# Recurrence pipeline rework: fp16 high-part chain run three steps ahead, fused state matmuls, and rescheduled block seeding and input projection

A Trainium2 kernel in raw Bass, reviewed for correctness before it was run.

## The reference

~~~python
import numpy as np
import jax
import jax.numpy as jnp
def _softmax(x, axis=-1):
    return jax.nn.softmax(x, axis=axis)
def _gelu(x):
    return jax.nn.gelu(x, approximate=True)
def _silu(x):
    return jax.nn.silu(x)
def _sigmoid(x):
    return jax.nn.sigmoid(x)
def _layernorm(x, axis=-1, eps=1e-05):
    m = jnp.mean(x, axis=axis, keepdims=True)
    v = jnp.var(x, axis=axis, keepdims=True)
    return (x - m) / jnp.sqrt(v + eps)
def _scatter_add(tgt, idx, src, axis=0):
    return tgt.at[idx].add(src)
def _segment_sum(src, seg, n):
    return jax.ops.segment_sum(src, seg, n)
kernel_name = 'mk_adaln_ffn_d1_seqx_r4_4a0a41'
def setup_inputs(seed: int=0):
    np.random.seed(seed)
    _w = jnp.asarray
    def _rec_inputs():
        import jax
        import jax.numpy as jnp
        _rk = jax.random.key(seed)
        x = -7.109e-05 + 0.9999 * jax.random.normal(jax.random.fold_in(_rk, 1), (2, 1024, 256), jnp.float32)
        _lenS = 1024 - jax.random.randint(jax.random.fold_in(_rk, 7), (2,), 0, max(1, 1024 // 4) + 1, jnp.int32)
        _lenS2 = 1024 - jax.random.randint(jax.random.fold_in(_rk, 8), (2,), 0, max(1, 1024 // 4) + 1, jnp.int32)
        cond_1024 = 0.00191187 + 0.999416 * jax.random.normal(jax.random.fold_in(_rk, 11), (2, 256), jnp.float32)
        return (x, cond_1024)
    x, cond_1024 = _rec_inputs()
    def _L0_cond_setup():
        import jax, jax.numpy as jnp
        import numpy as np
        N, T, D, H = (64, 64, 256, 256)
        key = jax.random.key(seed)
        k1, k2, k3, k4 = jax.random.split(key, 4)
        x = jax.random.normal(k1, (N, T, D), dtype=jnp.float32)
        h0 = jax.random.normal(k2, (N, H), dtype=jnp.float32)
        Wx = jax.random.normal(k3, (D, H), dtype=jnp.float32) / jnp.sqrt(jnp.float32(D))
        Wh = jax.random.normal(k4, (H, H), dtype=jnp.float32) / jnp.sqrt(jnp.float32(H))
        b = jnp.zeros((H,), dtype=jnp.float32)
        return {'x': x, 'h0': h0, 'Wx': Wx, 'Wh': Wh, 'b': b}
    _L0_cond_all = _L0_cond_setup()
    _L0_cond_in = {k: v for k, v in _L0_cond_all.items() if k in ('Wx', 'Wh', 'b')}
    del _L0_cond_all
    def _L0_ffn_setup():
        import jax, jax.numpy as jnp
        import numpy as np
        B, S, H = (2, 512, 256)
        E, I, K = (8, 1024, 2)
        def _moe_forward(x, gate_w, wg, wu, wd):
            b, s, h = x.shape
            x_flat = x.reshape(-1, h)
            logits = x_flat @ gate_w.T
            top_v, top_i = jax.lax.top_k(logits, K)
            probs = jax.nn.softmax(top_v.astype(jnp.float32), axis=-1).astype(logits.dtype)
            one_hot = jax.nn.one_hot(top_i, E, dtype=probs.dtype)
            combine = jnp.einsum('tk,tke->et', probs, one_hot)
            def body(acc, ws):
                wge, wue, wde, we = ws
                hidden = jax.nn.silu(x_flat @ wge.T) * (x_flat @ wue.T)
                return (acc + we[:, None] * (hidden @ wde.T), None)
            out, _ = jax.lax.scan(body, jnp.zeros_like(x_flat), (wg, wu, wd, combine))
            return out.reshape(b, s, h)
        key = jax.random.key(seed)
        ks = jax.random.split(key, 5)
        scale_h = 1.0 / np.sqrt(H)
        scale_i = 1.0 / np.sqrt(I)
        x = jax.random.normal(ks[0], (B, S, H), dtype=jnp.float32)
        gate_w = jax.random.normal(ks[1], (E, H), dtype=jnp.float32) * scale_h
        wg = jax.random.normal(ks[2], (E, I, H), dtype=jnp.float32) * scale_h
        wu = jax.random.normal(ks[3], (E, I, H), dtype=jnp.float32) * scale_h
        wd = jax.random.normal(ks[4], (E, H, I), dtype=jnp.float32) * scale_i
        return {'x': x, 'gate_w': gate_w, 'wg': wg, 'wu': wu, 'wd': wd}
    _L0_ffn_all = _L0_ffn_setup()
    _L0_ffn_in = {k: v for k, v in _L0_ffn_all.items() if k in ('gate_w', 'wg', 'wu', 'wd')}
    del _L0_ffn_all
    return {'x': x, 'cond_1024': cond_1024, 'L0_cond_Wx': _L0_cond_in['Wx'], 'L0_cond_Wh': _L0_cond_in['Wh'], 'L0_cond_b': _L0_cond_in['b'], 'L0_ffn_gate_w': _L0_ffn_in['gate_w'], 'L0_ffn_wg': _L0_ffn_in['wg'], 'L0_ffn_wu': _L0_ffn_in['wu'], 'L0_ffn_wd': _L0_ffn_in['wd']}
def reference(x, cond_1024, L0_cond_Wx, L0_cond_Wh, L0_cond_b, L0_ffn_gate_w, L0_ffn_wg, L0_ffn_wu, L0_ffn_wd):
    import jax
    import jax.numpy as jnp
    def _L0_cond_ref(x, h0, Wx, Wh, b):
        import jax, jax.numpy as jnp
        import numpy as np
        N, T, D, H = (64, 64, 256, 256)
        xW = jnp.einsum('ntd,dh->nth', x, Wx) + b
        def step(prev_h, xw_t):
            next_h = jnp.tanh(xw_t + prev_h @ Wh)
            return (next_h, next_h)
        _, hs = jax.lax.scan(step, h0, jnp.swapaxes(xW, 0, 1))
        return jnp.swapaxes(hs, 0, 1)
    def _L0_ffn_ref(x, gate_w, wg, wu, wd):
        import jax, jax.numpy as jnp
        import numpy as np
        B, S, H = (2, 512, 256)
        E, I, K = (8, 1024, 2)
        def _moe_forward(x, gate_w, wg, wu, wd):
            b, s, h = x.shape
            x_flat = x.reshape(-1, h)
            logits = x_flat @ gate_w.T
            top_v, top_i = jax.lax.top_k(logits, K)
            probs = jax.nn.softmax(top_v.astype(jnp.float32), axis=-1).astype(logits.dtype)
            one_hot = jax.nn.one_hot(top_i, E, dtype=probs.dtype)
            combine = jnp.einsum('tk,tke->et', probs, one_hot)
            def body(acc, ws):
                wge, wue, wde, we = ws
                hidden = jax.nn.silu(x_flat @ wge.T) * (x_flat @ wue.T)
                return (acc + we[:, None] * (hidden @ wde.T), None)
            out, _ = jax.lax.scan(body, jnp.zeros_like(x_flat), (wg, wu, wd, combine))
            return out.reshape(b, s, h)
        return _moe_forward(x, gate_w, wg, wu, wd)
    x = x + _L0_ffn_ref(_L0_cond_ref(x, cond_1024, L0_cond_Wx, L0_cond_Wh, L0_cond_b), L0_ffn_gate_w, L0_ffn_wg, L0_ffn_wu, L0_ffn_wd)
    return x
_drawn_inputs = setup_inputs
def setup_inputs(seed=0):
    import zlib
    import numpy as np
    out = dict(_drawn_inputs(seed))
    spreads = {'L0_cond_b': (0.0, 0.1)}
    factors = {}
    for name, (base, spread) in spreads.items():
        noise = np.random.default_rng([zlib.crc32(name.encode()), seed]).standard_normal(out[name].shape)
        drawn = base * np.exp(spread * noise) if base else spread * noise
        out[name] = jnp.asarray(drawn.astype(out[name].dtype))
    for name, factor in factors.items():
        out[name] = (out[name] * factor).astype(out[name].dtype)
    return out
~~~

## The kernel before

This version passed the check below.

Parts that the change does not touch are left out, as marked.

~~~python
from contextlib import ExitStack
import concourse.bass as bass
from concourse import mybir
F32 = mybir.dt.float32
F16 = mybir.dt.float16
I32 = mybir.dt.int32
ALU = mybir.AluOpType
ACT = mybir.ActivationFunctionType
AX = mybir.AxisListType
P = 128
SCALE = 16.0
NEG = -3.0e38
PAD = 8
TURN_ROWS_AT = (3, 4)
TANH_AT, RANK_AT, X_HI_AT = 12, 14, 22
TICKS = 19
FIRST = 32
START, PERIOD, HALF_T = 208 + FIRST, 24, 12
R = 64
WIDE, WIDE_FIRST = 30, 6
FRONT_AT = range(FIRST + 25, FIRST + 121, 12)
UNITS, FIRST_UNITS, FIRST_STEPS = 14, 24, 6
SILU_AT, HI_AT = (2, 8), (5, 11)
MUL_AT, LO_AT = (4, 10), (6, 0)
YT_AT, WEIGH_AT, X_OUT_AT = 12, (15, 18), (21, 22)
Y_TURN_AT, X_TURN_AT = (13, 14), (19, 20)
SLICE_AT, TAKE_AT, SHIFT_AT, PASS_AT = (7, 8, 9, 11), 19, (13, 14), 15
ADD_AT, SCATTER_AT = (16, 22), (0, 3, 6, 9)
EXTRA = 2
LAST_SCATTERS = (-10, -6, -4, -1)
def build(nc, xT, x, h0T, wx, wh, bias, gateT, w_all, tok0, out):
    B, T, D = x.shape
    H = wh.shape[0]
    E = gateT.shape[2]
    KC = H // P
    TOK = B * T
    STEPS = P // B
    N = T + FIRST
    NBLK = -(-N // STEPS)
    WCOL = w_all.shape[2]
    INNER = WCOL // (3 * KC)
    IC = INNER // P
    HC = IC // 2
    GU = KC * 2 * INNER
    QW = HC * R
    CHUNK = 512
    NCH = E * WCOL // CHUNK
    RING = 4
    REGION = TOK + P
    ROWP = H + PAD
    RT = 22
    NPAIR = (N - START) // PERIOD
    DYN = NPAIR + EXTRA
    J = E // 2
    W = 2 * TOK // R + J
    WL = W + 1
    BIG = 1.0e6
    SEEDS = -(-STEPS // 3) * 2 * B
    assert KC == 2 and B == 2 and HC * R * 2 == 512 and (N - START) % PERIOD == 0 and START - FIRST > 2 * NCH
    assert 2 * HC * KC * 3 == 2 * HALF_T * 2 and PERIOD == 2 * HALF_T and STEPS * B == P
    assert FIRST * B == R and N - (NBLK - 1) * STEPS == FIRST
    rows_dram = nc.dram_tensor("expert_rows", (E * REGION, ROWP), F32, kind="Internal").ap()
    rows_by_expert = rows_dram.rearrange("(e s) c -> s e c", e=E)
    w_cols = w_all.rearrange("p e c -> p (e c)")
    def pair_of(n):
        return divmod(n - START, PERIOD)
    def busy_act(n):
        p, o = pair_of(n)
        if p < -1 or (p == -1 and o not in X_OUT_AT):
            return False
        return o % HALF_T in SILU_AT + HI_AT or o in X_OUT_AT + WEIGH_AT + (YT_AT,)
    def rows_at(blk):
        return [tt for tt in range(5, STEPS) if not busy_act(blk * STEPS + tt)][:4]
    def late(blk):
        return max(1, rows_at(blk)[3] + 1 - RANK_AT)
    def first(blk):
        return 0 if blk else FIRST
    def x_hi_at(blk):
        if blk == 0:
            return FIRST + 3
        return [tt for tt in range(X_HI_AT, STEPS) if not busy_act(blk * STEPS + tt)][0]
    def scatter_steps(blk):
        n = blk * STEPS + TICKS + 1 + late(blk)
        if blk == NBLK - 1:
            return [max(n, N + k) for k in LAST_SCATTERS]
        return [m for m in range(n, n + 2 * PERIOD) if (m - START) % PERIOD in SCATTER_AT][:4]
    def count_step(blk):
        return scatter_steps(blk)[0] - 1 if blk == NBLK - 1 else scatter_steps(blk)[3] - 3
    def scattered(groups):
        return 64 * groups - 32 * (groups > 0) - 32 * (groups == NBLK)
    def pieces(blk):
        return (2, 3) if blk == 1 else (0, 1) if blk == NBLK else (0, 1, 2, 3)
    def slice_step(p):
        return START + (p - 1) * PERIOD + SLICE_AT[0]
    def counted(p):
        n = slice_step(p)
        return sum(count_step(blk) < n for blk in range(1, NBLK))
    with ExitStack() as ctx:
        def sb(name, shape, dt):
            return ctx.enter_context(nc.sbuf_tensor(name, shape, dt))
        def ps(name, shape, dt):
            return ctx.enter_context(nc.psum_tensor(name, shape, dt))
        def sem(name):
            return ctx.enter_context(nc.semaphore(name))
        w_hi = sb("w_hi", [P, E, WCOL], F16)
        w_lo = sb("w_lo", [P, E, WCOL], F16)
        w_hi_cols = w_hi[:].rearrange("p e c -> p (e c)")
        w_lo_cols = w_lo[:].rearrange("p e c -> p (e c)")
        ident32 = sb("ident32", [P, P], F32)
        ident16 = sb("ident16", [P, P], F16)
        tri = sb("tri", [P, P], F16)
        all1 = sb("all1", [P, P], F16)
        wh_hi = sb("wh_hi", [P, 2, H], F16)
        wh_lo = sb("wh_lo", [P, 2, H], F16)
        wh_hi_cols = wh_hi[:].rearrange("p k n -> p (k n)")
        early = sb("early", [P, 4 * H + P], F32)
        wx_hi = early[:, 0:H].bitcast(F16).rearrange("p (k n) -> p k n", k=2)
        wx_lo = early[:, H:2 * H].bitcast(F16).rearrange("p (k n) -> p k n", k=2)
        xt = early[:, 2 * H:3 * H].rearrange("p (k n) -> p k n", k=2)
        x_hi = early[:, 3 * H:3 * H + P].bitcast(F16).rearrange("p (k n) -> p k n", k=2)
        x_lo = early[:, 3 * H + P:4 * H].bitcast(F16).rearrange("p (k n) -> p k n", k=2)
        b_sb = sb("b_sb", [P, 2], F32)
        seed_cols = early[:, 4 * H:4 * H + SEEDS]
        seed = seed_cols.rearrange("p (t c b) -> p t c b", c=2, b=B)
        h0 = sb("h0", [P, 2, B], F32)
        hi = sb("hi", [P, 2, 2, P], F16)
        lo = sb("lo", [P, 2, 2, P], F16)
        h32 = sb("h32", [P, 8], F32)
        gate_hi = sb("gate_hi", [P, 2, E], F16)
        gate_lo = sb("gate_lo", [P, 2, E], F16)
        rev = sb("rev", [P, E], F32)
        base = sb("base", [P, E], F32)
        seen = sb("seen", [P, 2, E], F16)
        lg = sb("lg", [P, E], F32)
        lg2 = sb("lg2", [P, E], F32)
        pick = sb("pick", [P, E], F32)
        oh1 = sb("oh1", [P, E], F32)
        oh2 = sb("oh2", [P, E], F32)
        chosen = sb("chosen", [P, E], F16)
        here = sb("here", [P, 2], F32)
        rank = sb("rank", [P, E], F32)
        st = sb("st", [P, 8], F32)
        slot = sb("slot", [R, 2, 2], I32)
        tok = sb("tok", [P, 1], F32)
        rows = sb("rows", [P, 2, ROWP], F32)
        rows16 = rows[:, :, 0:H].bitcast(F16)
        meta = rows[:, :, H:H + 2]
        pad = sb("pad", [P, ROWP], F32)
        trash = sb("trash", [P, 1], F32)
# ... lines 150 to 247 left out
        s_sil = sem("silu_done")
        s_hid = sem("hidden_done")
        s_hhi = sem("hT_hi_done")
        s_hlo = sem("hT_lo_done")
        s_d = sem("down_done")
        s_yt = sem("yT_copied")
        s_yb = sem("y_turned")
        s_y = sem("y_weighed")
        s_scat = sem("y_added")
        s_scat_last = sem("y_added_last")
        block = ctx.enter_context(nc.Block())
        def preact(n):
            blk, t = divmod(n, STEPS)
            c = blk % 2 * P + t // 3 * 2 * B
            return xw[n % 3][:, c:c + 2 * B]
        def fixed(v):
            return isinstance(v, int)
        def wide(p):
            return fixed(p) and p < WIDE
        def expert(p, half):
            return (p + WIDE_FIRST) % E if wide(p) else 2 * (p % (E // 2)) + half
        def parts(p):
            return p if wide(p) else 2 * p - WIDE
        LISTED, ENDS = 13, 10
        def end_of(eng, j):
            return eng.value_load(ends[0:1, j:j + 1], min_val=1 + j, max_val=W) + DYN
        def end_of_all(eng):
            eng.wait_ge(s_ls, ENDS)
            return end_of(eng, J - 1)
        def split_of(blk, tt):
            n = blk * STEPS + tt - 4 - FIRST
            return n if 0 <= n < 2 * NCH else None
        def half_stage(n):
            return stage[:, n // 2 % RING, (n % 2) * CHUNK // 2:(n % 2 + 1) * CHUNK // 2]
        @block.sync
        def _(sp):
# ... lines 284 to 296 left out
            def load_pair(p, groups):
                sp.wait_ge(s_sc, scattered(groups))
                sp.wait_ge(s_row, p + 1 if fixed(p) else set_count)
                if not fixed(p) or p > 0:
                    sp.wait_ge(s_xtp, 2 * p if fixed(p) else turned_count)
                    sp.wait_ge(s_tk, 3 * p if fixed(p) else taken_count)
                for half in range(2):
                    row = sp.value_load(row_now[0:1, half:half + 1], min_val=0, max_val=E * REGION - R)
                    sp.dma_start(xrow[half * R:(half + 1) * R, :], rows_dram[bass.ds(row, R), :]).then_inc(s_xrow, 16)
            sp.wait_ge(s_prep, 5)
            for c in range(RING):
# ... lines 308 to 311 left out
            for n in range(FIRST, N):
# ... lines 313 to 320 left out
                if n == START + 1:
                    sp.dma_start(out[0:TOK, :], x.rearrange("b t d -> (b t) d")).then_inc(s_acc, 16)
                    sp.dma_start(out[TOK:TOK + P, :], pad[:, 0:H]).then_inc(s_acc, 16)
                if tt == max(X_HI_AT, first(blk)) + 8 and blk + 2 < NBLK:
                    load_x(blk + 2)
                if o == SLICE_AT[1] and p >= -1:
# ... lines 327 to 346 left out
        def _(pe):
            def xw_mm(blk, r, n):
                m, k = n // 6, n // 3 % 2
                w, xpart = ((wx_hi, x_hi), (wx_hi, x_lo), (wx_lo, x_hi))[n % 3]
                t0 = (r - blk * STEPS) % 3
                steps = len(range(t0, STEPS, 3))
                c = blk % 2 * P
                dst = xw[r][:, c:c + P].rearrange("p (t c b) -> p t c b", c=2, b=B)[:, 0:steps, m, :]
                mv = xpart[:, k, :].rearrange("p (t b) -> p t b", b=B)[:, t0:STEPS:3, :]
                return pe.matmul(dst, w[:, k, m * P:(m + 1) * P], mv, start=False, stop=False, skip_group_check=True)
            def next_xw(blk, tt):
                each = 1 if blk else 2
                n = tt - x_hi_at(blk) - 2
                if n == 0:
                    pe.wait_ge(s_xlo, blk + 2)
                if 0 <= n < 36 // each:
                    for k in range(each):
                        mm = xw_mm(blk + 1, (blk * STEPS + tt + 2) % 3, n // 3 * each + k)
                    if n == 36 // each - 1:
                        mm.then_inc(s_xw, 1)
                    return each
                return 0
            def hi_products(n):
                blk, tt = divmod(n - 1, STEPS)
                pe.wait_ge(s_hi, n - FIRST + 1)
                for w in (wh_hi, wh_lo):
                    for m in range(2):
                        for k in range(2):
                            mm = pe.matmul(preact(n)[:, B * m:B * m + B], w[:, k, m * P:(m + 1) * P],
                                           hi[:, blk % 2, k, B * tt:B * tt + B], start=False, stop=False,
                                           skip_group_check=True)
                mm.then_inc(s_zh, 1)
            def logits(i, g):
                if g > 0:
                    pe.wait_ge(s_cnt, g)
                else:
                    pe.wait_ge(s_prep, 5)
                n = 0
                for k in range(2):
                    for hp, gp in ((hi, gate_hi), (hi, gate_lo), (lo, gate_hi)):
                        mm = pe.matmul(p_lg, hp[:, i, k, :], gp[:, k, :], start=(n == 0), stop=(n == 5))
                        n += 1
                mm.then_inc(s_lg, 1)
            def turn_rows(i, g, part):
                pe.wait_ge(s_rt, g * RT + 1)
                src = lo if part else hi
                for k in range(2):
                    c = part * H + k * P
                    mm = pe.transpose(p_rows[:, c:c + P], src[:, i, k, :], ident16[:])
                mm.then_inc(s_tr, 1)
            def ranks(i, g):
                pe.wait_ge(s_rows, g * 4 + 4)
                pe.wait_ge(s_rt, g * RT + 13)
                pe.matmul(p_rank, tri[:], chosen[:], start=True, stop=False)
                pe.matmul(p_rank, all1[:], seen[:, i, :], start=False, stop=True)
                pe.matmul(p_cnt, all1[:], seen[:, 1 - i, :], start=False, stop=True,
                          skip_group_check=True).then_inc(s_rk, 1)
            def route(i, g, tt):
                blk = g + 1
# ... lines 406 to 408 left out
                if tt in TURN_ROWS_AT:
                    turn_rows(i, g, TURN_ROWS_AT.index(tt))
                    return 4
                if tt == RANK_AT + late(blk):
                    ranks(i, g)
                    return 3
                return 0
            def turn_x(p, part):
# ... lines 417 to 420 left out
                for c in range(KC * part, KC * part + KC):
                    mm = pe.transpose(p_x[:, c * P:(c + 1) * P], xrow16[:, c * P:(c + 1) * P], ident16[:])
                mm.then_inc(s_xtp, 1)
            def turn_y(p, m):
                if m == 0:
# ... lines 426 to 428 left out
                if m == 1:
                    mm.then_inc(s_yb, 1)
            def gate_up(p, half, e, up, g, n0, n1):
                q = 2 * p + half
# ... lines 433 to 449 left out
                if n1 == each * 3 * KC:
                    mm.then_inc(s_u if up else s_g, 1)
            def down(p, half, e, g, n0, n1):
                q = 2 * p + half
# ... lines 454 to 461 left out
                for n in range(n0, n1):
# ... lines 463 to 466 left out
                    mm = pe.matmul(p_yT[:, a:a + cols], w[:, e, col:col + P],
                                   part[half][:, g * QW + c * cols:g * QW + (c + 1) * cols], start=(opens and n == 0),
                                   stop=(closes and n % 6 == 5 and c == each - 1), skip_group_check=True)
                if n1 == each * 6:
                    mm.then_inc(s_d, 1)
            def keep_warm(dst, n):
                while n > 0:
                    pe.matmul(dst[:, 0:min(n, 4) * R], wh_hi[:, 0, 0:P], wh_hi_cols[:, 0:min(n, 4) * R],
                              start=False, stop=True, skip_group_check=True)
                    n -= 4
            def heavy(n):
                return pair_of(n)[1] in Y_TURN_AT + X_TURN_AT or (n >= STEPS and n % STEPS in (0,) + TURN_ROWS_AT)
            def tile(p, o, n):
                half, w = divmod(o, HALF_T)
                part, sub = divmod(w, 2)
                fewer = HALF_T + 2 * (heavy(n ^ 1) - heavy(n))
                n0, n1 = (2 * HALF_T - fewer, 2 * HALF_T) if sub else (0, fewer)
# ... lines 484 to 491 left out
                if part in (2, 5):
                    down(pq, hq, expert(pq, hq), part // 3, m0, m1)
                else:
                    gate_up(p, half, expert(p, half), int(part in (1, 4)), part // 3, m0, m1)
                return n1 - n0
            def free_cols(o):
                part = o % HALF_T // 2
                if part in (2, 5):
                    return p_yT[:, 2 * P:4 * P]
                dst = p_u if part in (1, 4) else p_g
                return dst[:, 0:QW] if part // 3 else dst[:, QW:2 * QW]
            def step(blk, i, tt):
                n = blk * STEPS + tt
                p, o = pair_of(n)
                last = blk == NBLK - 1
                pi, pt = (i, tt - 1) if tt else (1 - i, STEPS - 1)
                if not last and tt - first(blk) in (2, 3, 4):
                    pe.wait_ge(s_clr, 3 * blk + tt - first(blk) + 2)
                if n + 1 < N:
                    hi_products(n + 1)
                else:
                    pe.wait_ge(s_hi, T + 1)
                pe.wait_ge(s_lo, n - FIRST + 1)
                for m in range(2):
                    for k in range(2):
                        mm = pe.matmul(preact(n)[:, B * m:B * m + B], wh_hi[:, k, m * P:(m + 1) * P],
                                       lo[:, pi, k, B * pt:B * pt + B], start=False, stop=False, skip_group_check=True)
                mm.then_inc(s_pre, 1)
                units = 0
                if p >= 0:
                    units += tile(p, o, n)
                if not last:
                    units += next_xw(blk, tt)
                if blk:
                    units += route(1 - i, blk - 1, tt)
                if p >= 1 and o in Y_TURN_AT:
                    turn_y(p - 1, Y_TURN_AT.index(o))
                    units += 4
                if p >= -1 and o in X_TURN_AT:
                    turn_x(p + 1, X_TURN_AT.index(o))
                    units += 4
                if p >= 0:
                    keep_warm(free_cols(o), (FIRST_UNITS if n < START + FIRST_STEPS else UNITS) - units)
            pe.wait_ge(s_c, 1)
            for r in range(3):
                mm = pe.matmul(xw[r][:, 0:2 * P].rearrange("p (a c) -> p a c", a=2), all1[:],
                               all1[:].unsqueeze(1).to_broadcast([P, 2, P]), start=True, stop=True,
                               skip_group_check=True)
            mm.then_inc(s_bits, 1)
            for n in range(15):
                pe.matmul(bank[(3, 4, 6)[n % 3]][:].rearrange("p (a c) -> p a c", a=4), all1[:],
                          all1[:].unsqueeze(1).to_broadcast([P, 4, P]), start=True, stop=True, skip_group_check=True)
            pe.wait_ge(s_whi, 1)
            pe.wait_ge(s_prep, 2)
            pe.wait_ge(s_xlo, 1)
            pe.wait_ge(s_clr, 3)
            for r in range(3):
                for n in range(12):
                    mm = xw_mm(0, r, n)
            mm.then_inc(s_xw, 1)
            pe.wait_ge(s_whi, 2)
            pe.wait_ge(s_prep, 3)
            pe.wait_ge(s_cp, 5)
            hi_products(FIRST)
            for n in range(FIRST, N):
                step(n // STEPS, n // STEPS % 2, n % STEPS)
            ALL = HC * 6
            def finish_pair(p, e):
                for g in range(2):
                    down(p, 1, e, g, 0, ALL)
            def both(p, half, e, g):
                for up in range(2):
                    gate_up(p, half, e, up, g, 0, ALL)
            def whole_pair(p, j, between=None):
                ea, eb = 2 * j, 2 * j + 1
                both(p, 0, ea, 0)
                for m in range(2):
                    turn_y(p - 1, m)
                both(p, 0, ea, 1)
                both(p, 1, eb, 0)
                if between is not None:
                    between()
                both(p, 1, eb, 1)
# ... lines 575 to 579 left out
            g = NBLK - 1
            pe.wait_ge(s_hi, T + 1)
            pe.wait_ge(s_lo, T + 1)
            logits(g % 2, g)
            finish_pair(NPAIR - 1, expert(NPAIR - 1, 1))
# ... lines 585 to 587 left out
            ends_of = [pe.alloc_register(f"end_of_loop{j}") for j in range(J - 1)]
            to = []
            def load_ends():
                pe.wait_ge(s_ls, ENDS)
                three = pe.value_load(ends2[0:1, 1:2], min_val=1, max_val=(W << 16) + (W << 8) + W)
                last = end_of(pe, J - 1)
                for j, reg in enumerate(ends_of):
                    if j:
# ... lines 596 to 610 left out
        def _(act):
            def copy_rows(g, n):
# ... lines 613 to 615 left out
                cols = slice((n % 2) * H, (n % 2 + 1) * H)
                act.copy(rows16[:, n // 2, cols], p_rows[:, cols]).then_inc(s_rows, 1)
            def tanh_weight(g):
                act.wait_ge(s_rt, g * RT + 10)
                act.activation(st[:, 6:7], st[:, 5:6], ACT.Tanh, scale=0.5 / SCALE).then_inc(s_tanh, 1)
            def x_out(p, part):
                act.wait_ge(s_xtp, 2 * p + 2)
# ... lines 623 to 629 left out
            def silu(p, half, g):
                q = 2 * p + half
                act.wait_ge(s_g, 2 * q + g + 1)
                if not fixed(q) or q:
                    act.wait_ge(s_hlo, 2 * q + g - 1)
                act.activation(hid[:, g * QW:(g + 1) * QW], p_g[:, g * QW:(g + 1) * QW],
                               ACT.Silu, scale=1 / SCALE).then_inc(s_sil, 1)
            def hidden_hi(p, half, g):
                q = 2 * p + half
                act.wait_ge(s_hid, 2 * q + g + 1)
                if not fixed(q) or q > 1:
                    act.wait_ge(s_d, 2 * q + g - 3)
                act.copy(hT_hi[half][:, g * QW:(g + 1) * QW], hid[:, g * QW:(g + 1) * QW]).then_inc(s_hhi, 1)
            def copy_yT(p):
                act.wait_ge(s_d, 4 * p + 4)
                if not fixed(p) or p:
                    act.wait_ge(s_yb, p)
                act.copy(yT, p_yT[:, 0:2 * P]).then_inc(s_yt, 1)
            def weigh(p, half):
                if half == 0:
                    act.wait_ge(s_yb, p + 1)
                    act.wait_ge(s_yb, p + 1)
                act.wait_ge(s_mt, 2 * parts(p) + 2 * half + 2)
                part = slice(0, P) if wide(p) else slice(half * R, (half + 1) * R)
                act.activation(y_sb[part, :], p_y[part, :], ACT.Copy,
                               scale=weight_now[part, 0:1]).then_inc(s_y, 1)
            def split(n):
                c, cols = n // 2, slice(n * CHUNK // 2, (n + 1) * CHUNK // 2)
                act.wait_ge(s_st[c % RING], 16 * (c // RING + 1))
                act.activation(w_hi_cols[:, cols], half_stage(n), ACT.Copy, scale=SCALE).then_inc(s_ch, 1)
            def hi_of(n):
                blk, tt = divmod(n, STEPS)
                act.wait_ge(s_zh, n - FIRST + 1)
                src = preact(n).rearrange("p (c b) -> p c b", c=2)
                act.activation(hi[:, blk % 2, :, B * tt:B * tt + B], src, ACT.Tanh, scale=1 / SCALE).then_inc(s_hi, 1)
            def step(blk, i, tt):
                n = blk * STEPS + tt
                p, o = pair_of(n)
                if n + 1 < N:
                    hi_of(n + 1)
                act.wait_ge(s_pre, n - FIRST + 1)
                act.activation(h32[:, 4 * (tt % 2):4 * (tt % 2) + 4], preact(n), ACT.Tanh,
                               scale=1 / SCALE).then_inc(s_h32, 1)
                if p >= 0:
                    half, w = divmod(o, HALF_T)
                    if p == 0 and o == SILU_AT[0]:
                        act.wait_ge(s_cl, 2 * NCH)
                    if w in SILU_AT:
                        silu(p, half, SILU_AT.index(w))
                    if w in HI_AT:
                        hidden_hi(p, half, HI_AT.index(w))
                    if p >= 1 and o == YT_AT:
                        copy_yT(p - 1)
                    if p >= 1 and o in WEIGH_AT and (o == WEIGH_AT[0] or not wide(p - 1)):
                        weigh(p - 1, WEIGH_AT.index(o))
                if p >= -1 and o in X_OUT_AT:
                    x_out(p + 1, X_OUT_AT.index(o))
                if blk:
                    if tt in rows_at(blk):
                        copy_rows(blk - 1, rows_at(blk).index(tt))
                    if tt == TANH_AT:
                        tanh_weight(blk - 1)
                if blk < NBLK - 1 and tt == x_hi_at(blk):
                    act.wait_ge(s_x, 16 * (blk + 2))
                    act.wait_ge(s_xw, blk + 1)
                    act.copy(x_hi, xt).then_inc(s_xhi, 1)
                if split_of(blk, tt) is not None:
                    split(split_of(blk, tt))
            act.dma_start(wh_sb, wh.rearrange("(k p) n -> p k n", p=P)).then_inc(s_wh, 16)
            act.wait_ge(s_c, 1)
            act.activation(st[:, 7:8], all1[:, 0:1], ACT.Silu)
            act.wait_ge(s_wx, 32)
            act.activation(wx_hi, wx_sb, ACT.Copy, scale=SCALE).then_inc(s_whi, 1)
            act.wait_ge(s_x, 16)
            act.copy(x_hi, xt).then_inc(s_xhi, 1)
            act.wait_ge(s_wh, 16)
            act.activation(wh_hi[:], wh_sb, ACT.Copy, scale=SCALE).then_inc(s_whi, 1)
            act.wait_ge(s_h0, 16)
            act.copy(hi[:, 0, :, R - B:R], h0[:]).then_inc(s_hi, 1)
            hi_of(FIRST)
            for n in range(FIRST, N):
                step(n // STEPS, n // STEPS % 2, n % STEPS)
            def nothing(n):
                pass
            def whole_pair(p, between=nothing):
                silu(p, 0, 0)
                between(0)
                hidden_hi(p, 0, 0)
                silu(p, 0, 1)
                between(1)
                weigh(p - 1, 0)
                hidden_hi(p, 0, 1)
                silu(p, 1, 0)
                weigh(p - 1, 1)
                between(2)
# ... lines 725 to 747 left out
        def _(v):
# ... lines 749 to 825 left out
            def count(g):
                v.wait_ge(s_rk, g + 1)
                v.tensor_tensor(have[:], p_cnt, base[:], ALU.add).then_inc(s_cnt, 1)
            def make_slice(p, k, es=None):
                if es is None:
                    es = slice(expert(p, 0), expert(p, 1) + 1)
# ... lines 832 to 843 left out
                elif k == 1:
# ... lines 845 to 847 left out
                    else:
                        v.tensor_scalar(row_now[:], upto2[0:1, :], -float(R), None, ALU.add).then_inc(s_row, 1)
                    v.tensor_tensor(pos2[:], upto2[:], in_wide[:] if wide(p) else in_half[:], ALU.add).then_inc(s_sl, 1)
                elif k == 2:
                    v.wait_ge(s_sl, 5 * p + 2)
                    v.tensor_tensor(val2[:], pos2[:], begin, ALU.is_ge).then_inc(s_sl, 1)
                else:
                    v.wait_ge(s_sl, 5 * p + 3)
                    v.tensor_reduce(valid[:], val2[:], AX.X, ALU.add).then_inc(s_sl, 1)
                    v.tensor_copy(taken[:, es], upto2[:, 0:1] if wide(p) else upto2[:]).then_inc(s_sl, 1)
            def whole_slice(p, es=None):
                for k in range(4):
                    make_slice(p, k, es)
# ... lines 861 to 913 left out
            def take(p):
                v.wait_ge(s_xrow, 32 * (p + 1))
                v.tensor_scalar(off_row[:], xrow[:, H:H + 1], trash[:, 0:1], None, ALU.subtract).then_inc(s_tk, 1)
                if not fixed(p) or p:
                    v.wait_ge(s_mv, p)
# ... lines 919 to 941 left out
            def split(n):
                v.wait_ge(s_ch, n + 1)
                cols = slice(n * CHUNK // 2, (n + 1) * CHUNK // 2)
                v.scalar_tensor_tensor(out=w_lo_cols[:, cols], in0=half_stage(n), scalar=SCALE,
                                       in1=w_hi_cols[:, cols], op0=ALU.mult, op1=ALU.subtract).then_inc(s_cl, 1)
            def tile(p, o):
                half, w = divmod(o, HALF_T)
                if p >= 0 and w in MUL_AT:
                    times_up(p, half, MUL_AT.index(w))
# ... lines 951 to 953 left out
                    hidden_lo(p if half else p - 1, 1 - half, 1)
                if o in SLICE_AT:
                    make_slice(p + 1, SLICE_AT.index(o))
                if p >= 1 and o in SHIFT_AT and (o == SHIFT_AT[0] or not wide(p - 1)):
                    shift(p - 1, SHIFT_AT.index(o))
                if p >= 0 and o == PASS_AT:
                    pass_on(p)
                if o == TAKE_AT:
                    take(p + 1)
            def step(blk, i, tt):
                n = blk * STEPS + tt
                p, o = pair_of(n)
                last = blk == NBLK - 1
                v.wait_ge(s_h32, n - FIRST + 1)
                v.tensor_tensor(lo[:, i, :, B * tt:B * tt + B],
                                h32[:, 4 * (tt % 2):4 * (tt % 2) + 4].rearrange("p (c b) -> p c b", c=2),
                                hi[:, i, :, B * tt:B * tt + B], ALU.subtract).then_inc(s_lo, 1)
                if tt - first(blk) < 3 and not last:
                    v.tensor_copy(xw[n % 3][:, (1 - i) * P:(1 - i) * P + SEEDS], seed_cols).then_inc(s_clr, 1)
                if not last and tt == x_hi_at(blk) + 1:
                    v.wait_ge(s_xhi, blk + 2)
                    v.tensor_tensor(x_lo, xt, x_hi, ALU.subtract).then_inc(s_xlo, 1)
                if tt and split_of(blk, tt - 1) is not None:
                    split(split_of(blk, tt - 1))
                if tt == 0 and blk and split_of(blk - 1, STEPS - 1) is not None:
                    split(split_of(blk - 1, STEPS - 1))
                if p >= -1:
                    tile(p, o)
                if blk:
                    tick = tt if tt < RANK_AT else tt - late(blk)
                    if tt < RANK_AT or tick >= RANK_AT:
                        route(1 - i, blk - 1, tick)
                    if n == count_step(blk):
                        count(blk - 1)
# ... lines 988 to 990 left out
            v.memset(seen[:], 0.0).then_inc(s_c, 1)
            v.memset(rows[:, :, H:], 0.0)
            for half in range(2):
                v.memset(here[half * R:(half + 1) * R, 1 - half:2 - half], 1.0)
# ... lines 995 to 997 left out
            v.wait_ge(s_wx, 32)
            v.tensor_scalar(seed, b_sb[:].unsqueeze(1).unsqueeze(3).to_broadcast([P, SEEDS // (2 * B), 2, B]),
                            SCALE, None, ALU.mult).then_inc(s_prep, 1)
            v.wait_ge(s_prep, 1)
            v.wait_ge(s_bits, 1)
            for r in range(3):
                v.tensor_copy(xw[r][:, 0:SEEDS], seed_cols).then_inc(s_clr, 1)
            v.wait_ge(s_whi, 1)
            v.scalar_tensor_tensor(out=wx_lo, in0=wx_sb, scalar=SCALE, in1=wx_hi,
                                   op0=ALU.mult, op1=ALU.subtract).then_inc(s_prep, 1)
            v.wait_ge(s_xhi, 1)
            v.tensor_tensor(x_lo, xt, x_hi, ALU.subtract).then_inc(s_xlo, 1)
            v.wait_ge(s_whi, 2)
            v.scalar_tensor_tensor(out=wh_lo[:], in0=wh_sb, scalar=SCALE, in1=wh_hi[:],
                                   op0=ALU.mult, op1=ALU.subtract).then_inc(s_prep, 1)
            v.wait_ge(s_hi, 1)
            v.tensor_tensor(lo[:, 0, :, R - B:R], h0[:], hi[:, 0, :, R - B:R], ALU.subtract).then_inc(s_lo, 1)
            v.wait_ge(s_gate, 32)
            v.tensor_scalar(gate_hi[:], gate_sb, SCALE, None, ALU.mult).then_inc(s_prep, 1)
            v.wait_ge(s_prep, 4)
            v.scalar_tensor_tensor(out=gate_lo[:], in0=gate_sb, scalar=SCALE, in1=gate_hi[:],
# ... lines 1019 to 1021 left out
            v.tensor_copy(in_half[0:R, 0:1], hrow[0:R, 0:1]).then_inc(s_c, 1)
            v.tensor_scalar(in_wide[0:R, 0:1], hrow[0:R, 0:1], -float(R), None, ALU.add).then_inc(s_c, 1)
            v.tensor_scalar(in_wide[R:P, 1:2], hrow[R:P, 0:1], -float(R), None, ALU.add).then_inc(s_c, 1)
            v.tensor_scalar(in_half[R:P, 1:2], hrow[R:P, 0:1], -float(R), None, ALU.add).then_inc(s_c, 1)
            v.tensor_copy(taken[:], base[:]).then_inc(s_c, 1)
            v.wait_ge(s_c, 7)
# ... lines 1028 to 1082 left out
        def _(pool):
# ... lines 1084 to 1107 left out
            iota(hcol[:], [[1, WL]], 0).then_inc(s_padc, 1)
            def scatter_rows(blk, n, at=None):
                half, k = divmod(n, 2)
                if at is not None:
                    pool.wait_ge(s_hi, at - FIRST + 1)
                pool.wait_ge(s_rt, RT * blk)
                pool.indirect_dma_start(rows_dram, bass.IndirectOffsetOnAxis(ap=slot[:, half, k:k + 1], axis=0),
                                        rows[half * R:(half + 1) * R, k, :], None).then_inc(s_sc, 16)
            def add_half(p, half, weighed, added, s=s_scat):
                pool.wait_ge(s_acc, 32)
# ... lines 1118 to 1120 left out
                pool.indirect_dma_start(out, bass.IndirectOffsetOnAxis(ap=place_now[:, half:half + 1], axis=0),
                                        y_sb[part, :], None, compute_op=ALU.add).then_inc(s, 16)
            def add_static(p, half):
                if not wide(p):
                    add_half(p, half, parts(p) + half + 1, 16 * parts(p) + 16 * half)
                elif half == 0:
# ... lines 1127 to 1129 left out
                    pool.indirect_dma_start(out, bass.IndirectOffsetOnAxis(ap=place_wide[:, 0:1], axis=0),
                                            y_sb[:], None, compute_op=ALU.add).then_inc(s_scat, 16)
            for n in range(FIRST, N):
                blk, tt = divmod(n, STEPS)
# ... lines 1134 to 1159 left out
def kernel(x, cond_1024, L0_cond_Wx, L0_cond_Wh, L0_cond_b, L0_ffn_gate_w, L0_ffn_wg, L0_ffn_wu, L0_ffn_wd):
# ... lines 1161 to 1186 left out
    args = [nc.dram_tensor(k, v.shape, mybir.dt.from_np(v.dtype), kind="ExternalInput").ap() for k, v in arrays.items()]
    out = nc.dram_tensor("out", (b * t + P, d), F32, kind="ExternalOutput").ap()
# ... lines 1189 to 1192 left out
~~~

## The change

The change lets the fp16 high part of the recurrent state run LEAD = 3 steps ahead of the fp32-corrected state. Since n and n + 3 share a PSUM tensor, one matmul per (m, k) can apply `wh_hi` to the low part of step n and the high part of step n + 3 together. The `wh_lo` product moves off the critical path and is added to a pre-activation after the high part has been taken from it. Block seeding is rescheduled and the next block's input projection moves earlier, so that a block's columns are ready before the leading chain reaches them.

~~~diff
--- before.py
+++ after.py
@@ -11,9 +11,10 @@
 SCALE = 16.0
 NEG = -3.0e38
 PAD = 8
 TURN_ROWS_AT = (3, 4)
-TANH_AT, RANK_AT, X_HI_AT = 12, 14, 22
+TANH_AT, RANK_AT, X_HI_AT = 12, 14, 16
+LEAD = 3
 TICKS = 19
 FIRST = 32
 START, PERIOD, HALF_T = 208 + FIRST, 24, 12
 R = 64
@@ -77,9 +78,12 @@
         return 0 if blk else FIRST
     def x_hi_at(blk):
         if blk == 0:
             return FIRST + 3
-        return [tt for tt in range(X_HI_AT, STEPS) if not busy_act(blk * STEPS + tt)][0]
+        copies = rows_at(blk)
+        at = [tt for tt in range(X_HI_AT, STEPS) if tt not in copies and not busy_act(blk * STEPS + tt)][0]
+        assert at + 2 + 36 <= STEPS - LEAD
+        return at
     def scatter_steps(blk):
         n = blk * STEPS + TICKS + 1 + late(blk)
         if blk == NBLK - 1:
             return [max(n, N + k) for k in LAST_SCATTERS]
@@ -122,10 +126,10 @@
         b_sb = sb("b_sb", [P, 2], F32)
         seed_cols = early[:, 4 * H:4 * H + SEEDS]
         seed = seed_cols.rearrange("p (t c b) -> p t c b", c=2, b=B)
         h0 = sb("h0", [P, 2, B], F32)
-        hi = sb("hi", [P, 2, 2, P], F16)
-        lo = sb("lo", [P, 2, 2, P], F16)
+        state = sb("state", [P, 2, 2, 2, P], F16)
+        lo, hi = state[:, 0], state[:, 1]
         h32 = sb("h32", [P, 8], F32)
         gate_hi = sb("gate_hi", [P, 2, E], F16)
         gate_lo = sb("gate_lo", [P, 2, E], F16)
         rev = sb("rev", [P, E], F32)
@@ -259,8 +263,19 @@
         def preact(n):
             blk, t = divmod(n, STEPS)
             c = blk % 2 * P + t // 3 * 2 * B
             return xw[n % 3][:, c:c + 2 * B]
+        def state_at(n):
+            blk, t = divmod(n, STEPS)
+            return blk % 2, B * t
+        def h32_at(n):
+            return h32[:, 2 * B * (n % 2):2 * B * (n % 2 + 1)]
+        def two(first, second):
+            step = second.offset - first.offset
+            if step < 0:
+                return None
+            rows, cols = first.ap
+            return bass.AP(first.tensor, first.offset, [list(rows), [step, 2], list(cols)])
         def fixed(v):
             return isinstance(v, int)
         def wide(p):
             return fixed(p) and p < WIDE
@@ -358,25 +373,51 @@
                 each = 1 if blk else 2
                 n = tt - x_hi_at(blk) - 2
                 if n == 0:
                     pe.wait_ge(s_xlo, blk + 2)
+                    pe.wait_ge(s_clr, 3 * blk + 6)
                 if 0 <= n < 36 // each:
                     for k in range(each):
                         mm = xw_mm(blk + 1, (blk * STEPS + tt + 2) % 3, n // 3 * each + k)
                     if n == 36 // each - 1:
                         mm.then_inc(s_xw, 1)
                     return each
                 return 0
-            def hi_products(n):
-                blk, tt = divmod(n - 1, STEPS)
-                pe.wait_ge(s_hi, n - FIRST + 1)
-                for w in (wh_hi, wh_lo):
+            def product(out, w, m, k, moving):
+                return pe.matmul(out, w[:, k, m * P:(m + 1) * P], moving, start=False, stop=False,
+                                 skip_group_check=True)
+            def before(n, m):
+                return preact(n)[:, B * m:B * m + B]
+            def col(part, n, k):
+                i, c = state_at(n)
+                return part[:, i, k, c:c + B]
+            def ahead(n, ws):
+                for w in ws:
                     for m in range(2):
                         for k in range(2):
-                            mm = pe.matmul(preact(n)[:, B * m:B * m + B], w[:, k, m * P:(m + 1) * P],
-                                           hi[:, blk % 2, k, B * tt:B * tt + B], start=False, stop=False,
-                                           skip_group_check=True)
+                            mm = product(before(n, m), w, m, k, col(hi, n - 1, k))
                 mm.then_inc(s_zh, 1)
+            def state_products(n):
+                leads = n + LEAD < N
+                if leads:
+                    pe.wait_ge(s_hi, n + LEAD - FIRST + 1)
+                pe.wait_ge(s_lo, n - FIRST + 1)
+                for m in range(2):
+                    for k in range(2):
+                        mv = two(col(lo, n - 1, k), col(hi, n + LEAD - 1, k)) if leads else None
+                        to = two(before(n, m), before(n + LEAD, m)) if leads else None
+                        if leads and to is None:
+                            product(before(n + LEAD, m), wh_hi, m, k, col(hi, n + LEAD - 1, k))
+                        if to is None:
+                            mm = product(before(n, m), wh_hi, m, k, col(lo, n - 1, k))
+                        else:
+                            mm = product(to, wh_hi, m, k, mv)
+                mm.then_inc(s_pre, 1)
+            def low_weights(n):
+                pe.wait_ge(s_hi, n - FIRST + 1)
+                for m in range(2):
+                    for k in range(2):
+                        product(before(n, m), wh_lo, m, k, col(hi, n - 1, k))
             def logits(i, g):
                 if g > 0:
                     pe.wait_ge(s_cnt, g)
                 else:
@@ -503,21 +544,11 @@
             def step(blk, i, tt):
                 n = blk * STEPS + tt
                 p, o = pair_of(n)
                 last = blk == NBLK - 1
-                pi, pt = (i, tt - 1) if tt else (1 - i, STEPS - 1)
-                if not last and tt - first(blk) in (2, 3, 4):
-                    pe.wait_ge(s_clr, 3 * blk + tt - first(blk) + 2)
-                if n + 1 < N:
-                    hi_products(n + 1)
-                else:
-                    pe.wait_ge(s_hi, T + 1)
-                pe.wait_ge(s_lo, n - FIRST + 1)
-                for m in range(2):
-                    for k in range(2):
-                        mm = pe.matmul(preact(n)[:, B * m:B * m + B], wh_hi[:, k, m * P:(m + 1) * P],
-                                       lo[:, pi, k, B * pt:B * pt + B], start=False, stop=False, skip_group_check=True)
-                mm.then_inc(s_pre, 1)
+                state_products(n)
+                if n + 2 < N:
+                    low_weights(n + 2)
                 units = 0
                 if p >= 0:
                     units += tile(p, o, n)
                 if not last:
@@ -551,9 +582,11 @@
             mm.then_inc(s_xw, 1)
             pe.wait_ge(s_whi, 2)
             pe.wait_ge(s_prep, 3)
             pe.wait_ge(s_cp, 5)
-            hi_products(FIRST)
+            for n in range(FIRST, FIRST + LEAD):
+                pe.wait_ge(s_hi, n - FIRST + 1)
+                ahead(n, (wh_hi, wh_lo) if n < FIRST + 2 else (wh_hi,))
             for n in range(FIRST, N):
                 step(n // STEPS, n // STEPS % 2, n % STEPS)
             ALL = HC * 6
             def finish_pair(p, e):
@@ -657,20 +690,18 @@
                 c, cols = n // 2, slice(n * CHUNK // 2, (n + 1) * CHUNK // 2)
                 act.wait_ge(s_st[c % RING], 16 * (c // RING + 1))
                 act.activation(w_hi_cols[:, cols], half_stage(n), ACT.Copy, scale=SCALE).then_inc(s_ch, 1)
             def hi_of(n):
-                blk, tt = divmod(n, STEPS)
-                act.wait_ge(s_zh, n - FIRST + 1)
+                i, c = state_at(n)
                 src = preact(n).rearrange("p (c b) -> p c b", c=2)
-                act.activation(hi[:, blk % 2, :, B * tt:B * tt + B], src, ACT.Tanh, scale=1 / SCALE).then_inc(s_hi, 1)
+                act.activation(hi[:, i, :, c:c + B], src, ACT.Tanh, scale=1 / SCALE).then_inc(s_hi, 1)
             def step(blk, i, tt):
                 n = blk * STEPS + tt
                 p, o = pair_of(n)
-                if n + 1 < N:
-                    hi_of(n + 1)
                 act.wait_ge(s_pre, n - FIRST + 1)
-                act.activation(h32[:, 4 * (tt % 2):4 * (tt % 2) + 4], preact(n), ACT.Tanh,
-                               scale=1 / SCALE).then_inc(s_h32, 1)
+                act.activation(h32_at(n), preact(n), ACT.Tanh, scale=1 / SCALE).then_inc(s_h32, 1)
+                if n + LEAD < N:
+                    hi_of(n + LEAD)
                 if p >= 0:
                     half, w = divmod(o, HALF_T)
                     if p == 0 and o == SILU_AT[0]:
                         act.wait_ge(s_cl, 2 * NCH)
@@ -705,9 +736,11 @@
             act.wait_ge(s_wh, 16)
             act.activation(wh_hi[:], wh_sb, ACT.Copy, scale=SCALE).then_inc(s_whi, 1)
             act.wait_ge(s_h0, 16)
             act.copy(hi[:, 0, :, R - B:R], h0[:]).then_inc(s_hi, 1)
-            hi_of(FIRST)
+            for n in range(FIRST, FIRST + LEAD):
+                act.wait_ge(s_zh, n - FIRST + 1)
+                hi_of(n)
             for n in range(FIRST, N):
                 step(n // STEPS, n // STEPS % 2, n % STEPS)
             def nothing(n):
                 pass
@@ -965,12 +998,12 @@
                 p, o = pair_of(n)
                 last = blk == NBLK - 1
                 v.wait_ge(s_h32, n - FIRST + 1)
                 v.tensor_tensor(lo[:, i, :, B * tt:B * tt + B],
-                                h32[:, 4 * (tt % 2):4 * (tt % 2) + 4].rearrange("p (c b) -> p c b", c=2),
+                                h32_at(n).rearrange("p (c b) -> p c b", c=2),
                                 hi[:, i, :, B * tt:B * tt + B], ALU.subtract).then_inc(s_lo, 1)
                 if tt - first(blk) < 3 and not last:
-                    v.tensor_copy(xw[n % 3][:, (1 - i) * P:(1 - i) * P + SEEDS], seed_cols).then_inc(s_clr, 1)
+                    v.tensor_copy(xw[(n + 2) % 3][:, (1 - i) * P:(1 - i) * P + SEEDS], seed_cols).then_inc(s_clr, 1)
                 if not last and tt == x_hi_at(blk) + 1:
                     v.wait_ge(s_xhi, blk + 2)
                     v.tensor_tensor(x_lo, xt, x_hi, ALU.subtract).then_inc(s_xlo, 1)
                 if tt and split_of(blk, tt - 1) is not None:
~~~

## The check

The check is the build for the chip, then a run in the instruction-level simulator with its race detector on. The run must end, and the outputs must be finite and agree with the reference within bounds. The ways it can end:

A. it passes
B. a data race: two accesses to the same memory (SBUF, PSUM or DRAM) that nothing orders, a PSUM bank conflict among them
C. a semaphore race: a wait that different increments can meet, or an increment or clear that is not ordered with a wait and can change what the wait sees
D. deadlock or hang: instructions wait on each other for ever, whether the build finds the cycle, the simulator stops, or the run times out
E. NaN or inf turns up in an output or on the way
F. wrong values: finite, but they differ from the reference by more than the check allows
G. a read of memory that was never written or still holds another tile's data, or an access out of bounds
H. the build refuses the kernel: no space, an operand or instruction that the hardware rules do not allow, or a check of the builder such as low-precision accumulation
I. the chip stops the program with an error

## The review, before the run

Sizes: B = 2, T = 1024, STEPS = 64, N = 1056, NBLK = 17. `s_hi` is 1 after the h0 copy and n − 30 after `hi_of(n)`. `s_lo` is likewise n − 30 after lo(n).

**Steady state, hi chain against PSUM.**
- PE step n waits for `s_hi` ≥ n − 28, so `hi_of(n+2)` is complete. It then writes preact(n) and preact(n+3), both in xw[n%3].
- ACT reads that tensor after `s_pre`. `low_weights(n+2)` writes xw[(n+2)%3], whose reader `hi_of(n+2)` was covered by the `leads` wait.
- While `leads` holds, `low_weights` is safe. The cover comes from `state_products`, not from its own `pe.wait_ge(s_hi, n - FIRST + 1)`, which proves only that `hi_of(n-1)` is done.

**Tail.**
- At PE step 1053, `leads = n + LEAD < N` is 1056 < 1056, which is false, so the covering `s_hi` wait vanishes. `if n + 2 < N: low_weights(n + 2)` still issues `low_weights(1055)`.
- Its own wait is `s_hi` ≥ 1024, which `hi_of(1054)` meets. `hi_of(1055)` raises it to 1025.
- The other wait, `s_lo` ≥ 1022, means lo(1052), hence h32(1052). On ACT, `hi_of(1055)` is the instruction after h32(1052), so nothing says it has run.
- PE therefore accumulates into preact(1055), xw[2] columns 40:44, while ACT may be reading those same columns.
- The earlier version had `else: pe.wait_ge(s_hi, T + 1)` in its loop. Now that wait comes only after the loop.
- No other PE wait visible in steps 1052–1053 depends on ACT work after `hi_of(1055)`.

**Block clears.**
- DVE step n now seeds `xw[(n + 2) % 3]` after `s_h32` for n. That chain goes back to `s_pre`, incremented by the last matmul of `state_products(n)`.
- `low_weights(n+2)` follows that increment, writes the same xw[(n+2)%3], and increments nothing.
- At n = 32, DVE writes xw[1] columns 128:216 and PE writes xw[1] columns 44:48. The columns are disjoint, but they appear to lie in one bank and the same partitions.
- The Trainium skill's PSUM page says two engines on one bank and quadrant collide even at different columns. Only timing separates these two.
- The old code cleared xw[n%3] and gave PE a `s_clr` wait at ticks 2, 3 and 4.
- Later PE use of the bank, `state_products(n+2)`, follows `s_lo` of n + 1, which DVE issues after the clear.

**Checked and found safe.**
- `s_clr`: 3 initial increments plus 3 per block give 3·blk + 6 before `next_xw`, as waited.
- `x_hi_at` yields 16 or 17 after block 0, so projection ends by tick 54, before the lead crosses at tick 61. Block 0 runs ticks 37–54. The assertion holds (17 + 38 ≤ 61).
- Each xw[r] still gets its 12 projection products.
- `two`: the lo/hi step is always positive because hi sits 512 elements later. The output step is negative only when block parity goes 1 → 0, and separate products handle that case.
- Prologue: `ahead` gives steps 32 and 33 both weights and 34 only `wh_hi`. `low_weights(34)` at step 32 supplies the rest, so every step gets each product once.
- `s_zh` gets three increments for three waits. The PE, ACT, DVE chain always moves forward, so there is no cycle.
- `h32_at` alternates as before. ACT's rewrite is ordered by `s_lo`, then `s_pre`.
- hi slots of the previous block are overwritten from tick 61, after the early-tick routing reads visible here.
- Numerics: hi omits `wh_lo`, but h32 includes it and lo absorbs the difference. The error is about one more fp16 rounding.
- Written bits: only PE sets them, and `start=False` accumulates onto seeded columns as before.

The least trusted place is `low_weights`. Its wait is one `s_hi` count short once `leads` is false, and its writes signal nobody before the DVE clear. Timing probably keeps the values right, so a detector of unordered accesses should speak first.

Chances: A 0.14, B 0.74, C 0.02, D 0.02, E 0.01, F 0.03, G 0.01, H 0.02, I 0.01.

Forecast: B.

## The result

The version failed with a data race.

~~~text
PsumBankConflict: PSUM bank conflict (core 0): DVE WRITE(bank1) and the earlier PE WRITE(bank1) both use PSUM bank 1, partitions 0-31, and nothing orders them: the earlier instruction is PE instruction #82 and engine DVE is only synchronized with PE instructions through #78. Two engines may not access one 2048-byte PSUM bank within the same 32-partition quadrant at the same time, reads included and whether or not their bytes overlap (here partitions 0-127 on PE and 0-127 on DVE): the bank is one single-ported RAM per partition and the hardware does not arbitrate. On trn2 the NEFF runs to completion and NRT reports TRAINIUM_NC_ERROR_TYPE_PSUM_COLLISION (NRT_EXEC_COMPLETED_WITH_ERR, code 1004), a colliding read can return corrupted data and a colliding Activation or DVE write is mostly dropped; measured for every pairing of a PE write, an Activation read or write and a DVE read or write in one block, clean across quadrants and across banks. Order the two with a semaphore wait, or put them on different banks. (neuron-cc's scheduler fences such pairs, in a pass concourse does not run; Tile serializes the accesses to each PSUM bank.)
Prior Instruction I-1628 :  PE Matmult out=[dt.float32@bank1_set+46:[[512, 128], [1, 2]]] in=[dt.float16@state_set+706:[[1024, 128], [1, 2]], dt.float16@wh_lo_set+384:[[512, 128], [1, 128]]] start_tensor_calc=False stop_tensor_calc=False tile_size=(128, 128) tile_position=(0, 0) 
Current Instruction I-27957 : DVE TensorCopy out=[dt.float32@bank1_set+128:[[512, 128], [1, 88]]] in=[dt.float32@early_set+1024:[[1152, 128], [1, 88]]]  update:S[xw_seeded]++1
~~~

## The repair

A later version passed the same check. Against the failing version:

~~~diff
--- before.py
+++ after.py
@@ -263,18 +263,21 @@
         def preact(n):
             blk, t = divmod(n, STEPS)
             c = blk % 2 * P + t // 3 * 2 * B
             return xw[n % 3][:, c:c + 2 * B]
         def state_at(n):
             blk, t = divmod(n, STEPS)
             return blk % 2, B * t
         def h32_at(n):
             return h32[:, 2 * B * (n % 2):2 * B * (n % 2 + 1)]
+        def seeds(n):
+            blk, t = divmod(n, STEPS)
+            return blk < NBLK - 1 and t - first(blk) < 3
         def two(first, second):
             step = second.offset - first.offset
             if step < 0:
                 return None
             rows, cols = first.ap
             return bass.AP(first.tensor, first.offset, [list(rows), [step, 2], list(cols)])
         def fixed(v):
             return isinstance(v, int)
         def wide(p):
@@ -392,37 +395,38 @@
                 return part[:, i, k, c:c + B]
             def ahead(n, ws):
                 for w in ws:
                     for m in range(2):
                         for k in range(2):
                             mm = product(before(n, m), w, m, k, col(hi, n - 1, k))
                 mm.then_inc(s_zh, 1)
             def state_products(n):
                 leads = n + LEAD < N
-                if leads:
-                    pe.wait_ge(s_hi, n + LEAD - FIRST + 1)
+                pe.wait_ge(s_hi, min(n + LEAD, N) - FIRST + 1)
                 pe.wait_ge(s_lo, n - FIRST + 1)
                 for m in range(2):
                     for k in range(2):
                         mv = two(col(lo, n - 1, k), col(hi, n + LEAD - 1, k)) if leads else None
                         to = two(before(n, m), before(n + LEAD, m)) if leads else None
                         if leads and to is None:
                             product(before(n + LEAD, m), wh_hi, m, k, col(hi, n + LEAD - 1, k))
                         if to is None:
                             mm = product(before(n, m), wh_hi, m, k, col(lo, n - 1, k))
                         else:
                             mm = product(to, wh_hi, m, k, mv)
                 mm.then_inc(s_pre, 1)
             def low_weights(n):
                 pe.wait_ge(s_hi, n - FIRST + 1)
                 for m in range(2):
                     for k in range(2):
-                        product(before(n, m), wh_lo, m, k, col(hi, n - 1, k))
+                        mm = product(before(n, m), wh_lo, m, k, col(hi, n - 1, k))
+                if seeds(n - 2):
+                    mm.then_inc(s_zh, 1)
             def logits(i, g):
                 if g > 0:
                     pe.wait_ge(s_cnt, g)
                 else:
                     pe.wait_ge(s_prep, 5)
                 n = 0
                 for k in range(2):
                     for hp, gp in ((hi, gate_hi), (hi, gate_lo), (lo, gate_hi)):
                         mm = pe.matmul(p_lg, hp[:, i, k, :], gp[:, k, :], start=(n == 0), stop=(n == 5))
@@ -995,19 +999,20 @@
                     take(p + 1)
             def step(blk, i, tt):
                 n = blk * STEPS + tt
                 p, o = pair_of(n)
                 last = blk == NBLK - 1
                 v.wait_ge(s_h32, n - FIRST + 1)
                 v.tensor_tensor(lo[:, i, :, B * tt:B * tt + B],
                                 h32_at(n).rearrange("p (c b) -> p c b", c=2),
                                 hi[:, i, :, B * tt:B * tt + B], ALU.subtract).then_inc(s_lo, 1)
-                if tt - first(blk) < 3 and not last:
+                if seeds(n):
+                    v.wait_ge(s_zh, LEAD + 3 * blk + tt - first(blk) + 1)
                     v.tensor_copy(xw[(n + 2) % 3][:, (1 - i) * P:(1 - i) * P + SEEDS], seed_cols).then_inc(s_clr, 1)
                 if not last and tt == x_hi_at(blk) + 1:
                     v.wait_ge(s_xhi, blk + 2)
                     v.tensor_tensor(x_lo, xt, x_hi, ALU.subtract).then_inc(s_xlo, 1)
                 if tt and split_of(blk, tt - 1) is not None:
                     split(split_of(blk, tt - 1))
                 if tt == 0 and blk and split_of(blk - 1, STEPS - 1) is not None:
                     split(split_of(blk - 1, STEPS - 1))
                 if p >= -1:
~~~

## Which parts matter

Each of these was run through the same check:

- only the part of the repair at lines 272 to 272 (from `def two(first, second):`) of the failing version: failed with a data race, as before
- only the part of the repair at lines 401 to 402 (from `if leads:`) of the failing version: failed with a data race, as before
- the repair without its part at lines 401 to 402 (from `if leads:`) of the failing version: failed with a data race ("PsumBankConflict: PSUM bank conflict (core 0): PE WRITE(bank2) and the earlier Activation READ(bank2) both use PSUM bank 2, partitions 0-31, and nothing orders them: the earlier instruction is Activation instruction #2746 and engine PE is only synchronized with Activation instructions through #2745. Two engines may not access one 2048-byte PSUM bank within the same 32-partition quadrant at the same time, reads included and whether or not their bytes overlap (here partitions 0-127 on Activation and 0-127 on PE): the bank is one single-ported RAM per parti")
- the repair without its part at lines 419 to 419 (from `product(before(n, m), wh_lo, m, k, col(hi, n - 1, k))`) of the failing version: deadlocked ("DeadlockException: Deadlock detected! / simulate(): machine quiescent with 37 timeline(s) still parked — deadlock: /   core 0 I-1642: parked on DeviceAcquire { device: Engine { engine: PE, component: WAIT_STAGE }, role: OTHER, parts: DeviceParts { mask: 65535, mode: 0 } }")
- the repair without its part at lines 1004 to 1004 (from `if tt - first(blk) < 3 and not last:`) of the failing version: failed with a data race, as before

## Why

**The colliding pair.** The order of three things causes the fault.
- `state_products(n)` ends in `mm.then_inc(s_pre, 1)`.
- `low_weights(n + 2)` is issued after that increment, writes preact(n+2) in `xw[(n + 2) % 3]`, and increments nothing.
- VectorE seeds that same tensor, `v.tensor_copy(xw[(n + 2) % 3][:, (1 - i) * P:(1 - i) * P + SEEDS], seed_cols)`, behind only `v.wait_ge(s_h32, n - FIRST + 1)`. That wait leads back through ScalarE's h32 to `s_pre`. It covers `state_products(n)` and not the four matmuls behind it.

**Matching the message.** The first seed is at n = 32, block 0.
- It writes columns 128 to 215 of `xw[34 % 3]`, which is `xw[1]`. The message shows bank 1, offset 128, width 88.
- At PE step 32, `low_weights(34)` writes columns 44:48, and its m = 1 half starts at 46, as printed.
- The operands agree. `wh_lo` offset 384 is k = 1, m = 1. State offset 706 is 512 (hi) + 128 (k = 1) + 66 (step 33).
- The PE numbers agree, counting matmuls from 1: 3 + 15 + 36 + 20 (`ahead`) + 4 (`state_products(32)`) = 78. The four of `low_weights(34)` are 79 to 82. VectorE is synchronized through #78 and the collision is with #82.

The columns are disjoint. The conflict is over the bank, which one matmul's output may not cross. The set-up matmul on `xw[r][:, 0:2 * P]` covers both column ranges.

The version before seeded `xw[n % 3]`, whose last PE write was the one that carried `s_pre`. It also held PE with `s_clr` at ticks 2, 3 and 4 counted from a block's first step. The change moved the seed to another tensor and put an unsignalled writer on it.

**What removes it.** Two parts work together. The last matmul of `low_weights` now increments `s_zh` on seeding steps, and VectorE waits for `LEAD + 3 * blk + tt - first(blk) + 1`. The prologue leaves `s_zh` at 3, so n = 32 needs 4, and block 1 tick 0 needs 7; each value needs that step's own increment.
- Without the VectorE wait, the same race returns.
- Without the increment, the run deadlocks. In code order VectorE issues lo(32) and then waits for `s_zh` to reach 4, while the prologue's three are the only increments. PE passes step 33 on lo(32), then waits in step 34 for lo(33), which stands behind VectorE's wait. The printed line names a parked PE instruction but does not show which wait it stands at.

This is a cure. The increment sits on the engine instruction whose completion it reports.

**A second fault.** The `min(n + LEAD, N)` wait has nothing to do with the first message; alone, it leaves the race as before. Without it, the rest of the repair fails on bank 2, a PE write against an unordered ScalarE read. At step 1053 `leads` is false, so the one `s_hi` wait left in that step is `low_weights(1055)`'s own, `s_hi` ≥ 1024, which `hi_of(1054)` meets; the step's `s_lo` wait reaches h32(1052) on ScalarE and no further. `hi_of(1055)` reads `xw[2]` and directly follows h32(1052) on ScalarE. PE is synchronized through #2745, one short of the reader, #2746. The new wait demands 1025.

The helper `seeds` alone changes nothing.

**Not settled.** No run shows whether either pair overlaps in time, or whether the outputs would have been right.

## On a chip

It can do harm if the two accesses overlap: the Trainium skill's PSUM page says two engines in one bank and quadrant at once raise a collision error even at disjoint columns, and that a colliding VectorE write is mostly dropped, which here would lose seed values of the next block. Whether they overlap depends on timing that nothing shown measures, since VectorE reaches the seed only after ScalarE's h32 and its own subtraction.

## The review in hindsight

The review chose the right letter and described the reported pair. The deciding step was: "`low_weights(n+2)` follows that increment, writes the same xw[(n+2)%3], and increments nothing." Together with n = 32, columns 128:216 and 44:48, that is the tool's message.

Its weak points are order and one loose end. It took the tail at step 1053 before the block clears and named the short `s_hi` wait first in its closing. By its own numbers the seed at step 32 comes about a thousand steps earlier and so shows first. The tail fault is real too: the repair without the `min` wait stops there.

"they appear to lie in one bank" was left open, though the single matmul on `xw[r][:, 0:2 * P]` closes it, because one matmul's output stays within a bank. "Timing probably keeps the values right" is supported by no run.

## What to carry to other kernels

When work is moved behind the instruction that carries a semaphore increment, that increment no longer covers it. Recheck each engine that relied on the increment for the same PSUM bank, disjoint columns included. When a wait sits under a condition such as "there is a later step", check the last trips for work that relied on it and still issues. A new wait needs its increment, and a new increment its wait: here one without the other deadlocked or left the race.
